# A change to a kernel

A Trainium2 kernel in Tile. Each change is traced through the code before it is run; then its result is given, and at the end why.

## The inputs

The reference program's inputs, by name, type and shape:

~~~text
L0_attn_a_x: float32 [4, 512, 256]
L0_attn_a_qkv_w: float32 [16, 48]
L0_attn_a_conv_w0: float32 [8, 1, 3, 3]
L0_attn_a_conv_b0: float32 [8]
L0_attn_a_conv_w1: float32 [8, 1, 3, 3]
L0_attn_a_conv_b1: float32 [8]
L0_attn_a_proj_w: float32 [16, 16]
L0_attn_a_proj_b: float32 [16]
L0_attn_a_ln_w: float32 [16]
L0_attn_a_ln_b: float32 [16]
L0_attn_b_w_qkv: float32 [768, 256]
L0_attn_b_b_qkv: float32 [768]
L0_ffn_gate_W_packed: int32 [2048, 128]
L0_ffn_gate_scales: float32 [2048, 8]
L0_ffn_up_W_packed: int32 [2048, 128]
L0_ffn_up_scales: float32 [2048, 8]
L0_ffn_down_W_packed: int32 [256, 1024]
L0_ffn_down_scales: float32 [256, 64]
~~~

## The kernel

This version passes the check below. Parts that the changes do not touch are left out, as marked.

~~~python
from contextlib import ExitStack
import numpy as np
import concourse.bass as bass
import concourse.tile as tile
from concourse import mybir
from concourse.masks import make_identity
from concourse._compat import with_exitstack
F32 = mybir.dt.float32
F16 = mybir.dt.float16
I32 = mybir.dt.int32
AF = mybir.ActivationFunctionType
ALU = mybir.AluOpType
AX = mybir.AxisListType
P = 128
B, H, W = 4, 512, 256
C = 16
HEADS, HD = 16, 16
# ... lines 18 to 20 left out
MASK = -1e30
# ... lines 22 to 51 left out
):
    nc = tc.nc
    PE_ONLY = {mybir.EngineType.PE}
    const = ctx.enter_context(tc.tile_pool(name="const", bufs=1, side="left"))
    wpool = ctx.enter_context(tc.tile_pool(name="wffn", bufs=1, side="left"))
    side = ctx.enter_context(tc.tile_pool(name="ps2", bufs=2, space=bass.MemoryType.PSUM))
# ... lines 58 to 61 left out
    def one(name):
        return single.tile([P, 512], F32, tag="one", name=name)
# ... lines 64 to 67 left out
    X = [const.tile([P, 4, W], F32, name=f"X{b}") for b in range(B)]
# ... lines 69 to 72 left out
    def inv_root(dst, var, scale=1.0):
        n = dst.shape[-1]
        nc.gpsimd.tensor_scalar(dst, var, scale, EPS, ALU.mult, ALU.add)
        nc.gpsimd.tensor_tensor(dst, dst, mhalf[:, 0:n], ALU.pow)
    def newton_root(y, var, t, scale):
        nc.vector.tensor_scalar(var, var, scale, EPS, ALU.mult, ALU.add)
        nc.vector.tensor_scalar(y.bitcast(I32), var.bitcast(I32), -0.5, float(0x5F3759DF), ALU.mult, ALU.add)
        for _ in range(3):
# ... lines 81 to 86 stand in the diff
        nc.gpsimd.dma_start(out=wrep, in_=qkv_w.unsqueeze(0).broadcast_to([8, C, 48]))
        sh = aw.tile([P, 3, 8], F32, name="sh")
        nc.gpsimd.dma_start(out=sh, in_=shift)
        cw = aw.tile([P, 2, 3, 3, 8], F32, name="cw")
        for k, src in enumerate((conv_w0, conv_w1)):
# ... lines 92 to 94 left out
        prep = aw.tile([P, C], F32, name="prep")
        nc.gpsimd.dma_start(out=prep, in_=proj_w.unsqueeze(0).broadcast_to([8, C, C]))
        ones = aw.tile([C, P], F32, name="ones")
        nc.vector.memset(ones, 1.0)
        halves = aw.tile([P, 64, 2], F32, name="halves")
        iv = ident.rearrange("p (n t) -> p n t", t=2)
        nc.vector.tensor_tensor(halves[:, :, 0], iv[:, :, 0], iv[:, :, 1], ALU.add)
        nc.vector.tensor_scalar(halves[:, :, 0], halves[:, :, 0], 0.5, None, ALU.mult)
        nc.vector.tensor_copy(halves[:, :, 1], halves[:, :, 0])
        sel = aw.tile([P, 8, 2, 32], F32, name="sel")
        nc.gpsimd.memset(sel, 0.0)
        for hf in range(2):
            nc.gpsimd.tensor_copy(
                sel.rearrange("p q h (i t) -> p q h i t", t=2)[:, :, hf, :, hf],
                ident.rearrange("p (i q) -> p q i", q=8),
            )
        c.update(halves=halves.rearrange("p n t -> p (n t)"), sel=sel)
        yield c
        pm = aw.tile([P, 1], F32, name="pm")
        nc.vector.tensor_reduce(pm, prep, AX.X, ALU.add)
        nc.vector.tensor_scalar(pm, pm, 1.0 / C, None, ALU.mult)
        nc.vector.tensor_scalar(prep, prep, pm, None, ALU.subtract)
        yield c
        behind = last_on(mybir.EngineType.Pool).name
        lnw = aw.tile([P, C], F32, name="lnw")
        queue_behind(nc.gpsimd.dma_start(out=lnw, in_=ln_w.broadcast_to([P, C])), behind)
        lnb = aw.tile([P, 4], F32, name="lnb")
        for c4 in range(4):
# ... lines 123 to 126 left out
            queue_behind(ins, behind)
        cbcol = aw.tile([C, 1], F32, name="cbcol")
        for k in range(2):
# ... lines 130 to 132 left out
            queue_behind(ins, behind)
        pbrow = aw.tile([1, C], F32, name="pbrow")
        queue_behind(nc.gpsimd.dma_start(out=pbrow, in_=proj_b), behind)
        c.update(lnb=lnb)
        odd = aw.tile([P, 2], F32, name="odd")
        nc.vector.tensor_reduce(odd, sh[:, 1, :].rearrange("p (r t) -> p t r", t=2), AX.X, ALU.add)
        bw = aw.tile([P, 96], F32, name="bw")
        nc.vector.tensor_tensor(
            bw[:, 0:64].rearrange("p (e t) -> p e t", t=2), bcast(odd, 1, 32), bcast(wrep[:, 0:32], 2, 2), ALU.mult
        )
        for g in (4, 5):
            nc.vector.tensor_tensor(
                bw[:, 16 * g : 16 * g + 16].rearrange("p (t d) -> p t d", d=8),
                bcast(odd, 2, 8), bcast(wrep[:, 8 * g : 8 * g + 8], 1, 2), ALU.mult,
            )
        wc = aw.tile([P, 2, 3, 8], F32, name="wc")
        nc.vector.tensor_tensor(wc[:, 0], cw[:, 0, 1, :, :], bcast(wrep[:, 32:40], 1, 3), ALU.mult)
        nc.vector.tensor_tensor(wc[:, 1], cw[:, 1, :, 1, :], bcast(wrep[:, 40:48], 1, 3), ALU.mult)
        taps = aw.tile([P, 3, 2, 8], F32, name="taps")
        for t in range(3):
            nc.vector.tensor_tensor(taps[:, t], bcast(odd, 2, 8), bcast(wc[:, 1, 2 - t, :], 1, 2), ALU.mult)
        bl = aw.tile([P, 8, 8], F32, name="bl")
# ... lines 155 to 180 left out
    def window_load(a2, b, eng=None):
        xa = a2.tile([P, 8, P], F32, tag="xa", name=f"xa{b}")
        for s in range(8):
            (nc.sync if s % 2 == 0 else eng or nc.sync).dma_start(
                out=xa[:, s, :],
                in_=x[b].rearrange("(i s r) (h w) -> s i (r h) w", s=8, r=4, h=2)[s],
            )
        return xa
    def rows_shift(c, b):
        for i in range(4):
            nc.scalar.activation(X[b][:, i], X[b][:, i], AF.Identity, bias=c["lnb"][:, i : i + 1])
    def rows_load(b):
        nc.sync.dma_start(out=X[b], in_=x[b].rearrange("(i p) w -> p i w", p=P))
    def window_front(a1, a2, c, b, y, state):
        mean = a1.tile([P, 8], F32, tag="mean", name=f"mean{b}")
        off = a1.tile([P, 8], F32, tag="off", name=f"off{b}")
        rs = a1.tile([P, 8], F32, tag="rs", name=f"rsa{b}")
        mv = a1.tile([P, 8, 2], F32, tag="mv", name=f"mva{b}")
        def over_halves(n, src):
            ps = pair(f"pm{b}_{n}")[:, 0] if b in (1, 2) else one(f"pm{b}_{n}")
# ... lines 201 to 203 left out
        if b in (1, 2):
            junk = a1.tile([P, P], F32, tag="junk", name=f"junka{b}")
# ... lines 206 to 222 left out
            nc.gpsimd.tensor_tensor(mean, mean, rs, ALU.mult)
            yield 3.0
        else:
            for s in range(8):
                st = a2.tile([P, 6], F32, tag="st", name=f"sta{b}_{s}")
# ... lines 228 to 230 left out
            if b == 0:
                busy(8)
            mm = over_halves(0, mv.rearrange("p s t -> p (s t)")).rearrange("p (s t) -> p s t", t=2)
            nc.vector.tensor_tensor(off, mv[:, :, 0], mm[:, :, 0], ALU.subtract)
            nc.vector.tensor_tensor(off, off, off, ALU.mult)
            nc.vector.scalar_tensor_tensor(off, off, EPS, mm[:, :, 1], ALU.add, ALU.add)
# ... lines 237 to 239 left out
            behind = last_on(mybir.EngineType.DVE).name
            ins = nc.vector.scalar_tensor_tensor(mean, mm[:, :, 0], -1.0, rs, ALU.mult, ALU.mult)
            if b > 1:
                queue_behind(ins, behind)
        for s in range(8):
            if b > 1 and s == 4:
                yield 2.5
            if b == 0 and (s % 2 or s == 6):
                nc.vector.tensor_scalar(
                    y[:, s, :], y[:, s, :], rs[:, s : s + 1], mean[:, s : s + 1], ALU.mult, ALU.add
                )
            else:
                nc.scalar.activation(
# ... lines 253 to 259 stand in the diff
            nc.tensor.transpose(ps[:, s // 4, (s % 4) * P : (s % 4 + 1) * P], y[:, s, :], ident)
        if b == 0:
            busy(2)
        yT = a1.tile([P, 8, P], F32, tag="yT", name=f"yT{b}")
# ... lines 264 to 269 left out
        state[b, "turned"] = True
        yield 1.5
        T = a2.tile([P, 2, 8, 4, 64], F32, tag="T", name=f"T{b}")
        state[b] = (y, T)
        def across():
            lp = one(f"lepe{b}")
# ... lines 276 to 278 left out
        for hf in range(2):
# ... lines 280 to 291 left out
            for s in range(max(lo - 1, 0), min(hi + 1, 7) + 1):
                t0, t1 = max(0, lo - s + 1), min(3, hi + 2 - s)
                at = 384 + 16 * (s - 1 - lo)
                for r in range(4):
                    nc.tensor.matmul(
                        pss[r // 2][:, r % 2, at + 16 * t0 : at + 16 * t1],
# ... lines 298 to 318 left out
    def busy(n, src=None):
        ps = fbank.tile([P, 512], F32, tag="ps", name=f"idle{n}")
        src = ident if src is None else src
        for _ in range(n):
            nc.tensor.matmul(ps[:, 0 : src.shape[-1]], ident, src, start=True, stop=True)
    def window_parts(a1, a2, c, b, state):
        y, T = state[b]
        att = a1.tile([P, 8, 8, C], F32, tag="att", name=f"att{b}")
        state[b] = (y, att)
        tmp, got, es = {}, {}, {}
        def half(hf):
# ... lines 330 to 335 left out
            return got[kind, br]
        def pile(dst, parts):
            for n, part in enumerate(parts):
                nc.tensor.matmul(dst, ident, part, start=n == 0, stop=n == len(parts) - 1)
# ... lines 340 to 347 stand in the diff
        def products(br, hf):
            t = a1.tile([P, 4, 8, 64], F32, tag="tmp", bufs=2, name=f"tq{b}_{br}_{hf}")
            if br == 0:
                ins = nc.vector.tensor_tensor(
                    t.rearrange("p s d (k q) -> p (s d) k q", k=8),
                    bcast(T[:, hf, 0].rearrange("p s (d q) -> p (s d) q", q=8), 2, 8),
                    bcast(T[:, hf, 2].rearrange("p s (d k) -> p (s d) k", k=8), 3, 8),
# ... lines 355 to 365 stand in the diff
            if hf == 0:
                got["sc", br] = a1.tile([P, 8, 64], F32, tag="sc", bufs=2, name=f"sc{b}_{br}")
            dst = got["sc", br][:, half(hf)]
            if br == 0:
# ... lines 370 to 380 left out
        def peak(br):
            sc = got["sc", br]
            mx = a1.tile([P, 64], F32, tag="mx", name=f"mx{b}_{br}")
            sx = sc
            if ("piled", br) in got:
                sx = a1.tile([P, 8, 64], F32, tag="sc", bufs=2, name=f"sx{b}_{br}")
            if br == 0:
# ... lines 388 to 397 stand in the diff
            return nc.scalar.activation(flat(e), got["sx", br], AF.Exp, scale=8.0 ** -0.5)
        def total_here(br):
# ... lines 400 to 405 stand in the diff
        def shares(br):
# ... lines 407 to 413 stand in the diff
            if br == 0:
                nc.vector.tensor_tensor(
                    t.rearrange("p w k (q d) -> p (w k) q d", d=8),
                    bcast(flat(e[:, half(hf)]), 2, 8).rearrange("p (n q) d -> p n q d", q=8),
                    bcast(T[:, hf, 4].rearrange("p w (k d) -> p (w k) d", d=8), 2, 8),
# ... lines 419 to 424 stand in the diff
                        t[:, half(kh)].rearrange("p k s (j d) -> p k (s j) d", d=8),
                        bcast(e[:, half(kh), half(hf)].rearrange("p k s j -> p k (s j)"), 3, 8),
# ... lines 427 to 442 stand in the diff
                got["va", br] = at
            dst = bank("va", br)[:, 256 * hf : 256 * hf + 256]
            own = T[:, hf, 7 - br]
            pile(dst, [part(k, k + 1)[:, :, 0] for k in range(8)] + [own])
        def take_piled(br, hfs):
            rows = slice(4 * hfs[0], 4 * hfs[-1] + 4)
            nc.scalar.copy(
                att[:, rows, :, 8 * br : 8 * br + 8],
                bank("va", br)[:, 64 * rows.start : 64 * rows.stop].rearrange("p (s j d) -> p s j d", j=8, d=8),
            )
        return dict(
            products=products, scores_here=scores_here, scores_piled=scores_piled, peak=peak, power=power,
            total_here=total_here, total_piled=total_piled, shares=shares, weighted=weighted,
            values_here=values_here, values_piled=values_piled, take_piled=take_piled,
        )
    def window_middle(a1, a2, c, b, state):
        w = window_parts(a1, a2, c, b, state)
        def late(br):
            behind = last_on(mybir.EngineType.Activation).name
            queue_behind(w["power"](br), behind)
        for br in range(2):
            for hf in range(2):
                ins = w["products"](br, hf)
                if br == 0:
                    queue_behind(ins, state[b - 1, "moved"] if hf == 0 else state[f"f{b - 1}"])
                w["scores_here"](br, hf)
                yield 4.6
            w["peak"](br)
            yield 1.4
        late(0)
        late(1)
        for br in range(2):
            w["total_here"](br)
            w["shares"](br)
# ... lines 477 to 490 stand in the diff
        ss = a1.tile([P, 2, 32], F32, tag="ss", name=f"ss{b}")
        prs = a1.tile([P, 4, 8, 64], F32, tag="tmp", bufs=2, name=f"prw{b}")
        prs = [prs[:, 2 * hf].rearrange("p a n -> p (a n)").rearrange("p (n c) -> p n c", c=C) for hf in range(2)]
        def project(hf):
            n = f"{b}_{hf}"
            pss = pair(f"aTp{n}")
            ps = pss[:, 0, :]
            for s in range(4):
                nc.tensor.transpose(ps[:, s * P : (s + 1) * P], attf[:, 4 * hf + s], ident)
            aT = a1.tile([P, 4, P], F32, tag="aT", name=f"aT{n}")
            nc.scalar.copy(aT.rearrange("p s q -> p (s q)"), ps)
            yield 1.2
            ps = pss[:, 1, :]
            for s in range(4):
                nc.tensor.matmul(ps[:, s * P : (s + 1) * P], aT[:, s, :], c["pw"], start=True, stop=True)
# ... lines 506 to 515 stand in the diff
            newton_root(root[:, 0], ss.rearrange("p a n -> p (a n)"), root[:, 1], 1.0 / C)
            zs = []
            for hf in range(2):
                pr = prs[hf]
                nc.vector.tensor_tensor(pr, pr, bcast(root[:, 0, 32 * hf : 32 * hf + 32], 2, C), ALU.mult)
                z = a2.tile([P, 4, 4, 4, 8], F32, tag="sq", name=f"z{b}_{hf}")
                ins = nc.vector.tensor_tensor(
                    z.rearrange("p c i s j -> p (s j) i c"),
                    pr.rearrange("p n (i c) -> p n i c", c=4),
                    y[:, 4 * hf : 4 * hf + 4].rearrange("p s (j i c) -> p (s j) i c", j=8, c=4),
                    ALU.add,
                )
                zs.append(z)
            state[b, "z"], state[b, "moved"] = zs, ins.ins.name
            yield 7.2
        def move():
            ps = state[b, "moving"] = pair(f"zp{b}")
            for hf in range(2):
                z = state[b, "z"][hf]
                for q in range(8):
                    for c4 in range(4):
                        nc.tensor.matmul(
                            ps[32 * c4 : 32 * c4 + 32, q // 4, (q % 4) * P : (q % 4 + 1) * P],
                            c["sel"][:, q, hf, :],
                            z[:, c4].rearrange("p i s j -> p (i s j)"),
                            start=hf == 0 and q % 4 == 0,
                            stop=hf == 1,
                            skip_group_check=True,
                        )
        def add():
            to = X[b].rearrange("p i (s q j) -> p (i s) q j", s=4, q=8)
            ins = nc.vector.tensor_tensor(
                to, to, state[b, "moving"].rearrange("p a n -> p (a n)").rearrange("p (q n j) -> p n q j", q=8, j=8), ALU.add
# ... lines 549 to 557 stand in the diff
            pk = take(I32, f"pk{n}", at < 6, 0)
            nc.sync.dma_start(out=pk, in_=src[:, cols])
            sb = take(F32, f"sb{n}", at < 6, 1)
            nc.sync.dma_start(out=sb, in_=scl[:, cols].unsqueeze(1).broadcast_to([8, 16, 512]))
            w = temp.tile([P, 512], I32, tag="dw", name=f"dw{n}")
            nc.vector.tensor_scalar(w, pk, 12, 0x000F0000, ALU.logical_shift_left, ALU.bitwise_and)
            yield 0.4
            nc.vector.scalar_tensor_tensor(w, pk, 15, w, ALU.bitwise_and, ALU.bitwise_or)
            yield 0.5
            v = pk
            nc.vector.scalar_tensor_tensor(v, w, 3, w, ALU.logical_shift_left, ALU.bitwise_or)
            yield 0.5
            nc.vector.tensor_scalar(
                v, v, 9, 0x8E008E00 - (1 << 32), ALU.logical_shift_left, ALU.bitwise_and
            )
            yield 0.4
            halves16 = v.bitcast(F16).rearrange("p (n t) -> p n t", t=2)
            for par in range(2):
                nc.vector.scalar_tensor_tensor(
                    Wf[name][par][q], halves16[:, :, par], 16384.0, sb, ALU.mult, ALU.mult
                )
                yield 0.55
    def norm_rows(pool, b, name, out, first=4.5, at_once=False, aside=None):
        xb = X[b]
        mv = pool.tile([P, 4, 2], F32, tag="mv", name=f"mv_{name}")
        def behind(ins):
            if at_once:
                queue_behind(ins, before)
        before = last_on(mybir.EngineType.DVE).name
        for i in range(4):
            st = pool.tile([P, 6], F32, tag="st", name=f"st_{name}_{i}")
            behind(nc.vector.bn_stats(st, xb[:, i, :]))
            nc.vector.bn_aggr(mv[:, i, :], st)
        rs = pool.tile([P, 4], F32, tag="rs", name=f"rs_{name}")
        if aside is None:
            inv_root(rs, mv[:, :, 1])
        else:
            nc.vector.tensor_scalar(rs, mv[:, :, 1], EPS, None, ALU.add)
            nc.gpsimd.tensor_tensor(rs, rs, mhalf[:, 0:4], ALU.pow)
        xT = pool.tile([P, 2, 512], F32, tag="xT", name=f"xT_{name}", bufs=3)
        if at_once:
            yield 1.0
        if aside is not None:
            aside()
        before = last_on(mybir.EngineType.DVE).name
        ps = None if at_once else pair(f"xTp_{name}")
        xns = []
        for i in range(4):
            xn = pool.tile([P, 2, P], F32, tag="xn", name=f"xn_{name}_{i}", bufs=4)
            ins = nc.vector.tensor_scalar(
# ... lines 608 to 612 left out
                ALU.mult,
            )
            behind(ins)
            state[name] = ins.ins.name
            xns.append(xn)
            if not at_once:
                yield first if i == 0 else 0.6
            elif i < 3:
                continue
            else:
                yield first
# ... lines 624 to 627 left out
        if aside is not None:
            nc.scalar.copy(xT[:, 0], ps[:, 0])
            nc.scalar.copy(xT[:, 1], ps[:, 1])
        else:
            nc.scalar.copy(xT, ps)
        out.append(xT)
        yield 1.3
# ... lines 635 to 645 stand in the diff
                        yield
                    nc.tensor.matmul(
                        pg, Wf["g"][par][q][:, o : o + P], xT[:, par, :], start=par == 0, stop=par == 1
                    )
                gs = pool.tile([P, 512], F32, tag="gs", name=f"gs_{name}_{n}")
                if tanh:
                    nc.scalar.copy(gs, pg)
                    g2 = pool.tile([P, 512], F32, tag="g2", name=f"g2_{name}_{n}")
                    nc.scalar.activation(g2, gs, AF.Square, scale=0.044715 ** 0.5)
                    nc.vector.scalar_tensor_tensor(g2, g2, 1.0, gs, ALU.add, ALU.mult)
                    nc.scalar.activation(g2, g2, AF.Tanh, scale=0.7978845608028654)
# ... lines 657 to 662 stand in the diff
                        yield
                    nc.tensor.matmul(
                        pu, Wf["u"][par][q][:, o : o + P], xT[:, par, :], start=par == 0, stop=par == 1
                    )
                it = ipool.tile([P, 512], F32, tag="it", name=f"it_{name}_{n}")
                if tanh:
# ... lines 669 to 681 stand in the diff
                        po[:, 0:W],
                        inter[k][:, i * P : (i + 1) * P],
                        Wf["d"][par][j // 2][:, (j % 2) * W : (j % 2 + 1) * W],
                        start=k == 0,
                        stop=k == 7,
                    )
                    if k % 2:
                        yield
# ... lines 690 to 696 stand in the diff
                        )
    def causal_consts(bc, c):
        wqk_t = bc.tile([P, 2, 2, HEADS, HD], F32, name="wqk_t")
        wv_t = bc.tile([P, 2, 256], F32, name="wv_t")
# ... lines 701 to 706 left out
        queue_behind(nc.vector.memset(mask, 0.0), state["f3"])
        nc.gpsimd.affine_select(
            out=mask[:, 384:512], in_=mask[:, 384:512], pattern=[[-1, P]], compare_op=ALU.is_ge,
            fill=MASK, base=0, channel_multiplier=1,
        )
        sq = bc.tile([P, 4, HEADS, 32], F32, name="sq")
        queue_behind(nc.vector.memset(sq, 0.0), state["f3"])
        sk = [bc.tile([P, HEADS, 32], F32, name=f"sk{i}") for i in range(2)]
        for t in sk:
            queue_behind(nc.vector.memset(t, 0.0), state["f3"])
            nc.vector.memset(t[:, :, HD : HD + 1], -1.0)
        V = bc.tile([P, 4, HEADS, 32], F32, name="V")
        queue_behind(nc.vector.memset(V, 0.0), state["f3"])
        nc.vector.memset(V[:, :, :, HD : HD + 1], 1.0)
        with tc.tile_pool(name="prep", bufs=1, side="left") as prep_pool:
# ... lines 722 to 731 left out
            for kind in range(2):
# ... lines 733 to 736 left out
                raw.append(w)
# ... lines 738 to 742 left out
            ps = one("ropeT")
# ... lines 744 to 752 left out
            ps = one("biasT")
# ... lines 754 to 756 left out
    def causal_attention(b1, b2, b4, c, b, xT):
# ... lines 758 to 760 left out
        def project(i):
            ps = pair(f"qkv_b{b}_{i}")
            rows = slice(i * P, (i + 1) * P)
            for par in range(2):
                nc.tensor.matmul(
                    ps[:, 0, :], xT[:, par, rows], c["wqk"][:, :, par], start=par == 0, stop=par == 1
                )
            for par in range(2):
                nc.tensor.matmul(
                    ps[:, 1, 0:256], xT[:, par, rows], c["wv"][:, par, :], start=par == 0, stop=par == 1
                )
            qb = b2.tile([P, 2, HEADS, HD], F32, tag="qb", name=f"qb{b}_{i}")
            nc.vector.tensor_tensor(qb.rearrange("p k h d -> p (k h d)"), ps[:, 0, :], c["bias"], ALU.add)
            nc.vector.tensor_tensor(
                v[:, i, :, 0:HD],
                ps[:, 1, 0:256].rearrange("p (h d) -> p h d", d=HD),
                c["bv"].rearrange("p (h d) -> p h d", d=HD),
                ALU.add,
            )
            for kind, dst in ((0, sq[:, i]), (1, sk[i % 2])):
                cos, sin = rt[:, 2 * kind, i, 0:HD], rt[:, 2 * kind + 1, i, 0:HD]
                turned = b4.tile([P, HEADS, 2, 8], F32, tag="turned", name=f"turned{b}_{i}_{kind}")
                for half in range(2):
                    nc.gpsimd.tensor_tensor(
                        turned[:, :, half],
                        qb[:, kind, :, 8 - 8 * half : 16 - 8 * half],
                        bcast(sin[:, 8 * half : 8 * half + 8], 1, HEADS),
                        ALU.mult,
                    )
                straight = b2.tile([P, HEADS, HD], F32, tag="straight", name=f"straight{b}_{i}_{kind}")
                nc.vector.tensor_tensor(straight, qb[:, kind], bcast(cos, 1, HEADS), ALU.mult)
                nc.vector.tensor_tensor(
                    dst[:, :, 0:HD], straight, turned.rearrange("p h a d -> p h (a d)"), ALU.add
                )
        def turn(i):
            rows = slice(i * P, (i + 1) * P)
            ps = pair(f"qkT{b}_{i}")
            for kind, src in ((0, sq[:, i]), (1, sk[i % 2])):
                flat = src.rearrange("p h d -> p (h d)")
                for g in range(4):
                    nc.tensor.transpose(ps[:, kind, g * P : (g + 1) * P], flat[:, g * P : (g + 1) * P], ident)
            nc.scalar.copy(qT[:, :, rows], ps[:, 0, :].rearrange("p (g q) -> p g q", g=4))
            nc.scalar.copy(kT[:, :, rows], ps[:, 1, :].rearrange("p (g q) -> p g q", g=4))
# ... lines 804 to 812 left out
        def maxima(g, tiles, key):
            pss = banks[key] = [pair(f"s{b}_{g}_{tiles[0]}_{k}") for k in range(2)]
            at = 0
# ... lines 816 to 829 left out
            def take(k):
# ... lines 831 to 853 left out
        def weights(g, tiles, key=None):
            at0 = 512 - sum(512 - kt * P for kt in tiles)
            pss = banks.pop(key) if key else [pair(f"sT{b}_{g}_{tiles[0]}_{k}") for k in range(2)]
            at = at0
# ... lines 858 to 870 left out
            def take(k):
                e = b4.tile([P, 2, 512], F32, tag="e", name=f"e{b}_{g}_{tiles[0]}_{k}")
                nc.scalar.activation(e[:, :, 0 : 512 - at0], pss[k][:, :, at0:512], AF.Exp)
                at = 0
# ... lines 875 to 884 left out
        def values(g, tiles):
            if tiles[0] == 0:
                outs[g] = one(f"o{b}_{g}")
            for kt in tiles:
                n = 512 - kt * P
                for hl in range(4):
                    h0 = 32 * hl
                    e, at = es[g, kt, hl // 2]
# ... lines 893 to 918 left out
        for tiles, us in (((3,), 3.6), ((2, 0), 3.8), ((1,), 3.4)):
# ... lines 920 to 958 left out
    def causal_end(b):
# ... lines 960 to 966 left out
        next(more, None)
        next(rows)
        yield next(more, 1.0)
        yield from more
        drain(rows)
    def weave(main, work, share):
        with tc.manual_schedule(engines=PE_ONLY):
            owed = 0.0
            for w in work:
                owed += w * share
                while owed >= 0.86:
                    owed -= 0.86
                    next(main, None)
            for _ in main:
                pass
    def queue_behind(ins, name):
        tc.add_manual_dep(
            ins.ins, name,
            mybir.DependencyInfo(mybir.DependencyClass.NoSync, mybir.DependencyReason.DATA),
            reason="issue order",
        )
    def last_on(engine):
        return next(i for i in reversed(nc.cur_bb.bb.instructions) if i.engine == engine)
    def until(work, state, b):
        while (b, "turned") not in state:
            w = next(work, None)
            if w is None:
                return
            yield w
    def drain(work):
        for _ in work:
            pass
# ... lines 999 to 1001 left out
    def along(work, other, n):
        for w in work:
            yield w + some(other, n)
        for w in other:
            yield w
    def some(work, n):
        return sum(next(work, 0.0) for _ in range(n))
    def between(work, other):
        for w in work:
            yield w
            next(other, None)
        yield from other
    def amid(work, other):
        due = next(other, None)
        for w in work:
            yield w
            if due is not None:
                due -= w + 1.5
                if due <= 0.0:
                    due = next(other, None)
                    yield 0.8
        while due is not None:
            yield due
            due = next(other, None)
    got, mine, state = [], [], {}
    with ExitStack() as left:
        aw = left.enter_context(tc.tile_pool(name="aw", bufs=1, side="left"))
        a1 = left.enter_context(tc.tile_pool(name="a1", bufs=1, side="left"))
        a2 = left.enter_context(tc.tile_pool(name="a2", bufs=2, side="left"))
        f1 = ctx.enter_context(tc.tile_pool(name="f1", bufs=2, side="right"))
        i1 = ctx.enter_context(tc.tile_pool(name="i1", bufs=10, side="right"))
        def take(dt, name, early, k):
# ... lines 1034 to 1052 stand in the diff
                rows_load(b)
            drain(front)
# ... lines 1055 to 1062 stand in the diff
            next(ahead)
            w["products"](1, 0)
            w["scores_piled"](1, 0)
            some(words, 2)
            w["peak"](0)
            w["power"](0)
            next(ahead)
            w["products"](1, 1)
            w["scores_piled"](1, 1)
            w["total_here"](0)
            w["shares"](0)
            w["weighted"](0, 0)
            next(ahead)
            w["peak"](1)
            w["power"](1)
            w["values_piled"](0, 0)
            w["weighted"](0, 1)
            w["values_piled"](0, 1)
            w["total_here"](1)
            next(ahead)
            rows_shift(wconst, 0)
            w["shares"](1)
            w["weighted"](1, 0)
            w["values_piled"](1, 0)
            w["weighted"](1, 1)
            w["take_piled"](0, (0, 1))
            w["take_piled"](1, (0,))
            project, turn, move, add = window_back(a1, a2, wconst, 0, state)
# ... lines 1091 to 1097 stand in the diff
            next(first)
# ... lines 1099 to 1104 stand in the diff
            some(words, 3)
            move()
            after = [last_on(mybir.EngineType.SP)]
            add()
            drain(ahead)
            busy(4, wconst["sel"].rearrange("p q h n -> p (q h n)"))
            drain(norm_rows(f1, 0, "f0", got, aside=lambda: some(words, 3)))
            del state["due"]
# ... lines 1113 to 1123 stand in the diff
            yield from between(scaled(middle, (0.79, 1.24, 1.22)[b - 1]), until(other, state, b + 1))
            project, turn, move, add = window_back(a1, a2, wconst, b, state)
            for hf in range(2):
                yield from project(hf)
            wait = sum(turn())
            if b + 1 < B:
                next(other)
                wait = 3.5
            yield wait
            move()
            yield 0.9
            add()
            if b + 1 < B:
                yield 1.4
                drain(other)
            yield from norm_rows(f1, b, f"f{b}", got, 7.5)
# ... lines 1140 to 1146 stand in the diff
    def passes():
        yield from ffn(f1, i1, 3, got[3], "f3", True, False)
        for b in range(3):
            yield from ffn(f1, i1, b, got2[b], f"s{b}", True, True)
    def beside_causal():
        yield from causal_consts(bc, cc)
        b1 = ctx.enter_context(tc.tile_pool(name="b1", bufs=1, side="left"))
        b2 = ctx.enter_context(tc.tile_pool(name="b2", bufs=2, side="left"))
        b4 = ctx.enter_context(tc.tile_pool(name="b4", bufs=4, side="left"))
        other = norm_rows(f1, 1, "b1", mine, 5.0, True)
        for b in range(B):
            work = scaled(causal_attention(b1, b2, b4, cc, b, mine[b]), 0.8 if b == 0 else 1.045)
            yield from amid(work, other)
            other = causal_end(b)
        yield from other
    weave(passes(), beside_causal(), 1.0)
    weave(ffn(f1, i1, 3, got2[3], "s3", False, True), iter(()), 1.0)
def _constants():
# ... lines 1165 to 1173 left out
    for half, sign in ((0, -1.0), (1, 1.0)):
        d = slice(8 * half, 8 * half + 8)
# ... lines 1176 to 1180 left out
def _lay_out(inp):
    asc = np.ascontiguousarray
    got = {n[3:]: np.asarray(v) for n, v in inp.items()}
    w = got["attn_b_w_qkv"].reshape(HEADS, 3, HD, W)
    bias = got["attn_b_b_qkv"].reshape(HEADS, 3, HD)
    turn = np.r_[8:16, 0:8]
    wqk = np.zeros((4, HEADS, 32, W), np.float32)
    bqk = np.zeros((4, HEADS, 32), np.float32)
    for kind in range(2):
        wqk[2 * kind, :, :HD] = w[:, kind]
        wqk[2 * kind + 1, :, :HD] = w[:, kind][:, turn]
        bqk[2 * kind, :, :HD] = bias[:, kind]
        bqk[2 * kind + 1, :, :HD] = bias[:, kind][:, turn]
# ... lines 1194 to 1221 left out
def kernel(**inputs):
# ... lines 1223 to 1230 left out
    for name, a in laid.items():
        arrays[f"in_{name}_dram"] = a
        args.append(nc.dram_tensor(f"in_{name}_dram", a.shape, _mybir.dt.from_np(a.dtype), kind="ExternalInput").ap())
    args.append(nc.dram_tensor("out_0_dram", (B, H, W), _mybir.dt.float32, kind="ExternalOutput").ap())
# ... lines 1235 to 1238 left out
~~~

## The check

Each version is built for the chip and then run in the instruction-level simulator with its race detector on. The run must end, and the outputs must be finite and agree with the reference within bounds. A version can fail by a data race, a semaphore race, a deadlock, NaN or inf, wrong values, a read of memory that it has not written, or a refusal by the build. The simulator fills memory that was never written with NaN and refuses most reads of bytes that still belong to an earlier tile. Tile gives a tile its slot at its first write; tiles of one tag take their slots in the order in which the code first writes them, while other ready work may be reordered; a deadlock over slots is found when the kernel is built.

## Change 1, to the kernel above

~~~diff
--- before.py
+++ after.py
@@ -81,6 +81,37 @@
             nc.vector.tensor_tensor(t, y, y, ALU.mult)
             nc.vector.scalar_tensor_tensor(t, t, -0.5, var, ALU.mult, ALU.mult)
             nc.vector.scalar_tensor_tensor(y, t, 1.5, y, ALU.add, ALU.mult)
+    class Pace:
+        def __init__(self):
+            self.pe = self.dve = 0.0
+            self.due, self.main, self.fill = [], iter(()), None
+        def push(self, do, us):
+            self.due.append((self.pe + us, do))
+        def one(self):
+            ready, do = self.due.pop(0)
+            do()
+            self.dve = max(self.dve, ready) + 0.6
+        def room(self, n=1):
+            while len(self.due) > n:
+                self.one()
+        def spend(self, us):
+            self.dve += us
+            while True:
+                if self.pe + 0.4 <= self.dve:
+                    next(self.main, None)
+                    self.pe += 0.86
+                elif self.due and self.due[0][0] <= self.dve:
+                    self.one()
+                else:
+                    break
+        def matmuls(self, us):
+            self.pe += us
+    pace = []
+    def paced(us):
+        if pace:
+            pace[0].spend(us)
+            if pace[0].fill is not None:
+                pace[0].fill()
     def window_consts(aw):
         c = {}
         wrep = aw.tile([P, 48], F32, name="wrep")
@@ -253,7 +284,7 @@
                     y[:, s, :], y[:, s, :], AF.Identity, bias=mean[:, s : s + 1], scale=rs[:, s : s + 1]
                 )
         if b == 0:
-            busy(8)
+            busy(12)
         yield 5.5 if b < 2 else 3.0
         ps = pair(f"yTp{b}")
         for s in range(8):
@@ -340,8 +371,10 @@
         def fold(part, dst, last):
             for n in (4, 2):
                 nc.vector.tensor_tensor(part(0, n), part(0, n), part(n, 2 * n), ALU.add)
+                paced(0.3 * n)
             if last is None:
                 nc.vector.tensor_tensor(dst, part(0, 1), part(1, 2), ALU.add)
+                paced(0.35)
             else:
                 nc.vector.tensor_tensor(part(0, 1), part(0, 1), part(1, 2), ALU.add)
                 nc.vector.tensor_tensor(dst, part(0, 1), last, ALU.add)
@@ -355,11 +388,13 @@
                     ALU.mult,
                 )
                 tmp["s", br, hf] = lambda d0, d1: t[:, :, d0:d1]
+                paced(2.2)
             else:
                 for sh in range(2):
                     ins = nc.vector.tensor_tensor(
                         t[:, :, half(sh)], bcast(T[:, sh, 1], 1, 4), bcast(T[:, hf, 3], 2, 4), ALU.mult
                     )
+                    paced(1.14)
                 tmp["s", br, hf] = lambda d0, d1: t.rearrange("p k s e -> p (k s) e")[:, :, 8 * d0 : 8 * d1]
             return ins
         def scores_here(br, hf):
@@ -388,10 +423,13 @@
                 sv, sxv = (t.rearrange("p s (k j) -> p s k j", k=8) for t in (sc, sx))
                 mv = mx.rearrange("p (s j) -> p s j", j=8)
                 nc.vector.tensor_reduce(mv, sv.rearrange("p s k j -> p s j k"), AX.X, ALU.max)
+                paced(1.0)
                 nc.vector.tensor_tensor(sxv, sv, bcast(mv, 2, 8), ALU.subtract)
             else:
                 nc.vector.tensor_reduce(mx, sc.rearrange("p k n -> p n k"), AX.X, ALU.max)
+                paced(1.0)
                 nc.vector.tensor_tensor(sx, sc, bcast(mx, 1, 8), ALU.subtract)
+            paced(0.6)
             got["sx", br] = sx.rearrange("p a n -> p (a n)")
         def power(br):
             e = es[br] = a2.tile([P, 8, 8, 8], F32, tag="ek", name=f"ek{b}_{br}")
@@ -400,6 +438,7 @@
             sm = got["sm", br] = a1.tile([P, 64], F32, tag="sm", name=f"sm{b}_{br}")
             order = "p s k j -> p s j k" if br == 0 else "p k s j -> p s j k"
             nc.vector.tensor_reduce(sm.rearrange("p (s j) -> p s j", j=8), es[br].rearrange(order), AX.X, ALU.add)
+            paced(1.0)
         def total_piled(br):
             got["sm", br] = one(f"sm{b}_{br}")[:, 0:64]
             pile(got["sm", br], [es[br][:, :, k] if br == 0 else es[br][:, k] for k in range(8)])
@@ -407,7 +446,9 @@
             e = es[br]
             inv = a1.tile([P, 8, 8], F32, tag="inv", name=f"inv{b}_{br}")
             nc.vector.reciprocal(inv.rearrange("p s j -> p (s j)"), got["sm", br])
+            paced(0.5)
             nc.vector.tensor_tensor(e, e, bcast(inv, 2, 8) if br == 0 else bcast(inv, 1, 8), ALU.mult)
+            paced(0.6)
         def weighted(br, hf):
             e = es[br]
             t = a1.tile([P, 4, 8, 64] if br == 0 else [P, 8, 4, 64], F32, tag="tmp", bufs=2, name=f"tv{b}_{br}_{hf}")
@@ -419,6 +460,7 @@
                     ALU.mult,
                 )
                 tmp["v", br, hf] = lambda k0, k1: t[:, :, k0:k1]
+                paced(2.2)
             else:
                 for kh in range(2):
                     nc.vector.tensor_tensor(
@@ -427,16 +469,19 @@
                         bcast(T[:, kh, 5], 2, 4).rearrange("p k s (j d) -> p k s j d", d=8),
                         ALU.mult,
                     )
+                    paced(1.14)
                 tmp["v", br, hf] = lambda k0, k1: t[:, k0:k1].rearrange("p k s n -> p s k n")
         def values_here(br, hf):
             dst = att[:, half(hf), :, 8 * br : 8 * br + 8]
             part = tmp["v", br, hf]
             for n in (4, 2, 1):
                 nc.vector.tensor_tensor(part(0, n), part(0, n), part(n, 2 * n), ALU.add)
+                paced(0.07 + 0.27 * n)
             nc.vector.tensor_tensor(
                 dst, part(0, 1)[:, :, 0].rearrange("p s (j d) -> p s j d", d=8),
                 T[:, hf, 7 - br].rearrange("p s (j d) -> p s j d", d=8), ALU.add
             )
+            paced(0.35)
         def values_piled(br, hf, at=None):
             part = tmp["v", br, hf]
             if at is not None:
@@ -477,14 +522,8 @@
             yield 2.3
             for hf in range(2):
                 w["weighted"](br, hf)
-                if b == 1 and br == 1 and hf == 0:
-                    yield 4.0
-                    w["values_piled"](br, hf, one(f"va{b}"))
-                    w["take_piled"](br, (hf,))
-                    yield 1.0
-                else:
-                    w["values_here"](br, hf)
-                    yield 5.1
+                w["values_here"](br, hf)
+                yield 5.1
     def window_back(a1, a2, c, b, state):
         y, att = state[b]
         attf = att.rearrange("p s j c -> p s (j c)")
@@ -506,10 +545,13 @@
             yield 0.0
             pr = a2.tile([P, 32, C], F32, tag="pr", name=f"pr{n}")
             nc.vector.tensor_tensor(pr, ps.rearrange("p (n c) -> p n c", c=C), bcast(c["pb"], 1, 32), ALU.add)
+            paced(0.6)
             sq = a2.tile([P, 32, C], F32, tag="sq", name=f"sqa{n}")
             nc.scalar.activation(sq, pr, AF.Square)
             nc.vector.tensor_tensor(prs[hf], pr, bcast(c["lnw"], 1, 32), ALU.mult)
+            paced(0.6)
             nc.vector.tensor_reduce(ss[:, hf], sq, AX.X, ALU.add)
+            paced(0.6)
             yield 1.8
         def turn():
             root = a1.tile([P, 2, 64], F32, tag="root", name=f"root{b}")
@@ -549,9 +591,10 @@
             )
             state["due"] = ins.ins.name
         return project, turn, move, add
+    WORDS = ("g0", "u0", "g1", "u1", "d0", "d1", "g2", "u2", "g3", "u3", "d2", "d3")
     def dequant(take, temp):
         mats = {"g": (gate_p, gate_s), "u": (up_p, up_s), "d": (down_p, down_s)}
-        for at, n in enumerate(("g0", "u0", "g1", "u1", "d0", "d1", "g2", "u2", "g3", "u3", "d2", "d3")):
+        for at, n in enumerate(WORDS):
             name, q = n[0], int(n[1])
             src, scl = mats[name]
             cols = slice(q * 512, (q + 1) * 512)
@@ -635,11 +678,14 @@
     def behind_due(ins):
         if "due" in state:
             queue_behind(ins, state["due"])
-    def ffn(pool, ipool, b, xT, name, tanh, last):
+    def ffn(pool, ipool, b, xT, name, tanh, last, later=None):
         for half in range(2):
             inter = []
             for n in range(8 * half, 8 * half + 8):
                 q, o = n // 4, (n % 4) * P
+                if later:
+                    later.room()
+                    later.want(f"g{q}")
                 pg = fbank.tile([P, 512], F32, tag="ps", name=f"pg_{name}_{n}")
                 for par in range(2):
                     if par:
@@ -657,6 +703,9 @@
                 else:
                     nc.scalar.activation(gs, pg, AF.Gelu_apprx_tanh)
                 yield
+                if later:
+                    later.room()
+                    later.want(f"u{q}")
                 pu = fbank.tile([P, 512], F32, tag="ps", name=f"pu_{name}_{n}")
                 for par in range(2):
                     if par:
@@ -669,13 +718,21 @@
                     gu = pool.tile([P, 512], F32, tag="gu", name=f"gu_{name}_{n}")
                     nc.vector.scalar_tensor_tensor(gu, pu, 0.5, gs, ALU.mult, ALU.mult)
                     nc.vector.scalar_tensor_tensor(it, g2, 1.0, gu, ALU.add, ALU.mult)
+                elif later:
+                    later.push(lambda it=it, pu=pu, gs=gs: nc.vector.tensor_tensor(it, pu, gs, ALU.mult), 1.3)
                 else:
                     behind_due(nc.vector.tensor_tensor(it, pu, gs, ALU.mult))
                 inter.append(it)
                 yield
             for i in range(4):
+                if later:
+                    later.room()
                 po = fbank.tile([P, 512], F32, tag="ps", name=f"po_{name}_{half}_{i}")
                 for k in range(8):
+                    if later and i == 0 and k == 6:
+                        later.room(0)
+                    if later and i == 0 and k % 4 == 0:
+                        later.want(f"d{2 * half + k // 4}")
                     n = 8 * half + k
                     j, par = n // 2, n % 2
                     nc.tensor.matmul(
@@ -690,7 +747,12 @@
                 parts = 2 if b == B - 1 and last and half == 1 and i == 3 else 1
                 for n in range(parts):
                     at = slice(n * W // parts, (n + 1) * W // parts)
-                    behind_due(nc.vector.tensor_tensor(X[b][:, i, at], po[:, at], X[b][:, i, at], ALU.add))
+                    def put(i=i, at=at, po=po):
+                        return nc.vector.tensor_tensor(X[b][:, i, at], po[:, at], X[b][:, i, at], ALU.add)
+                    if later:
+                        later.push(put, 0.4)
+                    else:
+                        behind_due(put())
                     if last and half == 1:
                         (nc.scalar if n else nc.sync).dma_start(
                             out=out[b, i * P : (i + 1) * P, at], in_=X[b][:, i, at]
@@ -1034,19 +1096,24 @@
             pool, tag = (i1, "it") if early else (f1, ("g2", "gu")[k])
             return pool.tile([P, 512], dt, tag=tag, name=name)
         xa = window_load(a2, 0, nc.scalar)
-        made = window_consts(aw)
-        words = dequant(take, a1)
+        consts = window_consts(aw)
+        made = [0]
+        def counted():
+            for w in dequant(take, a1):
+                made[0] += 1
+                yield w
+        words = counted()
         with tc.manual_schedule(
             engines={mybir.EngineType.PE, mybir.EngineType.DVE, mybir.EngineType.Activation}
         ):
-            wconst = next(made)
+            wconst = next(consts)
             front = window_front(a1, a2, wconst, 0, xa, state)
             next(front)
-            next(made)
+            next(consts)
             next(front)
-            next(made)
+            next(consts)
             some(front, 2)
-            some(words, 6)
+            some(words, 7)
             some(front, 3)
             ahead = window_front(a1, a2, wconst, 1, window_load(a2, 1), state)
             for b in range(B):
@@ -1055,8 +1122,8 @@
             w = window_parts(a1, a2, wconst, 0, state)
             w["products"](0, 0)
             w["scores_piled"](0, 0)
-            next(made)
-            some(words, 1)
+            next(consts)
+            some(words, 3)
             next(ahead)
             w["products"](0, 1)
             w["scores_piled"](0, 1)
@@ -1091,7 +1158,7 @@
             first, second = project(0), project(1)
             next(first)
             w["values_here"](1, 1)
-            next(made)
+            next(consts)
             some(words, 1)
             next(first)
             next(second)
@@ -1099,6 +1166,7 @@
             next(second)
             next(second)
             some(ahead, 2)
+            busy(4, wconst["sel"].rearrange("p q h n -> p (q h n)"))
             for b in range(1, B):
                 rows_shift(wconst, b)
             drain(turn())
@@ -1113,11 +1181,89 @@
         after += [last_on(eng) for eng in (mybir.EngineType.DVE, mybir.EngineType.Activation)]
         for ins in after:
             left.enter_context(tc.issue_after(ins))
+        def first_slot():
+            run = Pace()
+            run.main = ffn(f1, i1, 0, got[0], "f0", False, False, later=run)
+            xa = window_load(a2, 2)
+            other = window_front(a1, a2, wconst, 2, xa, state)
+            w = window_parts(a1, a2, wconst, 1, state)
+            first_made = made[0]
+            def pieces(n, us=0.6):
+                for _ in range(n):
+                    if next(words, None) is not None:
+                        run.spend(us)
+            def fill():
+                while made[0] - first_made < min(0.8 * run.dve - 4.0, 46):
+                    pieces(1)
+            def want(name):
+                while made[0] < 6 * WORDS.index(name) + 6:
+                    next(words)
+                    run.dve += 0.6
+            run.want = want
+            def step():
+                if (2, "turned") not in state:
+                    next(other)
+            pace.append(run)
+            run.fill = fill
+            for br in range(2):
+                for hf in range(2):
+                    w["products"](br, hf)
+                    w["scores_here"](br, hf)
+                    step()
+                w["peak"](br)
+                step()
+            behind = last_on(mybir.EngineType.Activation).name
+            queue_behind(w["power"](0), behind)
+            queue_behind(w["power"](1), last_on(mybir.EngineType.Activation).name)
+            pieces(4)
+            project, turn, move, add = window_back(a1, a2, wconst, 1, state)
+            first, second = project(0), project(1)
+            for br in range(2):
+                w["total_here"](br)
+                w["shares"](br)
+                step()
+                for hf in range(2):
+                    w["weighted"](br, hf)
+                    if (br, hf) == (1, 1):
+                        next(first)
+                        run.matmuls(0.9)
+                    w["values_here"](br, hf)
+                    step()
+                    if (br, hf) == (1, 0):
+                        next(first)
+                        run.matmuls(0.5)
+            next(second)
+            run.matmuls(0.5)
+            run.fill = None
+            next(first, None)
+            next(second)
+            run.matmuls(0.9)
+            pieces(2)
+            next(second, None)
+            next(second, None)
+            next(other)
+            run.matmuls(3.7)
+            drain(turn())
+            run.spend(6.2)
+            move()
+            run.matmuls(3.8)
+            pieces(72)
+            run.spend(max(0.0, run.pe - run.dve))
+            add()
+            run.spend(1.2)
+            drain(other)
+            run.matmuls(2.5)
+            for _ in norm_rows(f1, 1, "f1", got, aside=lambda: run.spend(2.0)):
+                run.spend(0.45)
+            run.room(0)
+            pace.clear()
+            for _ in run.main:
+                pass
+            run.room(0)
+            del state["due"]
         def beside_window(b):
             middle = window_middle(a1, a2, wconst, b, state)
             other = iter(())
-            if b == 1:
-                middle = along(middle, words, 4)
             if b + 1 < B:
                 xa = window_load(a2, b + 1)
                 other = window_front(a1, a2, wconst, b + 1, xa, state)
@@ -1140,7 +1286,9 @@
             del state["due"]
             if b == 3:
                 yield from norm_rows(f1, 0, "b0", mine, 0.4)
-        for b in range(3):
+        with tc.manual_schedule(engines={mybir.EngineType.PE, mybir.EngineType.DVE}):
+            first_slot()
+        for b in range(1, 3):
             weave(ffn(f1, i1, b, got[b], f"f{b}", False, False), beside_window(b + 1), 1.0)
     bc = ctx.enter_context(tc.tile_pool(name="bc", bufs=1, side="left"))
     cc, got2 = {}, []
~~~

### Trace

**Step 1. The hunks, in order.**
- `Pace`, `pace` and `paced` are new; they hold Python bookkeeping with a queue of deferred emissions and no buffers.
- `busy(8)` becomes `busy(12)`, on fbank tag "ps".
- `paced(...)` calls are added in `fold`, `products`, `peak`, `total_here`, `shares`, `weighted`, `values_here` and `project`.
- `window_middle` loses its b == 1 branch (`one(f"va{b}")`, `take_piled`).
- `WORDS` names the dequant order.
- `ffn` gains `later`, with deferred `it` multiplies and `put` adds; it touches tags "ps", "gs" and "it".
- Setup renames the constants generator to `consts`, counts words in `made`, shifts word counts and adds `busy(4, sel)`.
- `first_slot` replaces window 1's weave, with PE and DVE under manual order; the later loop starts at b = 1.

**Step 2. Names.** All five old `next(made)` calls now read `next(consts)`. `Pace.one` is a method and leaves the function `one` alone. `run.want` and `run.fill` are set before any `spend`, so before `ffn` first runs. `pace` is empty in setup, so `paced` does nothing there, and `pace.clear()` silences it for windows 2 and 3.

**Step 3. Can a weight be read before it is dequantised?** Each matrix yields six times, each yield after its instruction, and `made` rises before it is passed on. Setup takes 7+3+2+1+3+3 = 19, so g0, u0 and g1 are complete and u1 has its first step.
- `want("g0")` needs 6 and `want("u1")` needs 24, so 5 more are drawn if the count is still 19.
- `want("d0")` at k = 0 needs 30, and `want("d1")` at k = 4 needs 36.
- The last, "d3", needs 6·11+6 = 72, which is the total.

The matmul reads `Wf["d"][par][j // 2]`, where j // 2 = n // 4 = 2·half + k // 4, exactly the name wanted. Every write is emitted ahead of its reader. `next(words)` is not called past 72, so no StopIteration escapes into `ffn`.

**Step 4. Can `fill` loop for ever or re-enter a generator?** It stops at 46 new words, and 72−19 = 53 exist. `fill` calls `run.spend`, not `paced`. `spend` advances `main`; inside it `want` draws `words`, which is suspended at that moment, and `room` only emits DVE instructions. No generator is entered twice.

**Step 5. Is `it` read before its deferred write?** At n = 7 the `room()` before `pu` leaves at most it6 queued, and the push makes it two. At i = 0 `room()` emits it6; at k = 6 `later.room(0)` emits it7. The matmuls for k = 0..5 read tiles written earlier, and k = 6 and 7 follow the flush. Half 1 repeats this with put3 at the head of the queue. The lambdas bind `it`, `pu`, `gs`, `po`, `i` and `at` as defaults, so no late binding picks up another tile.

**Step 6. Do the deferred reads exhaust slots?** The fbank depth stands in left-out lines, so the worst plausible case is two. pg0 takes A and pu0 takes B, with mult0 queued. pg1 takes A after gelu0; pu1 takes A after gelu1, since B is still held. Before pg2, `room()` sees [mult0, mult1] and emits mult0, freeing B. For the adds, `room()` before po2 emits put0, leaving po1 alone live. So two suffice. "gs" has f1's 2 buffers: at gelu2 only gs1 is pending, which fits.

Tag "it" has 10 slots. At most 8 products live beside one dequant pair `pk`, `sb`: 8+2 = 10. d1's pair is emitted after d0's last read. Words from index 6 on use "g2" and "gu", which `ffn` leaves unused with `tanh` False. That count is exact and needs no later instruction to free a slot.

**Step 7. Window 1 tiles.** `window_back` is called early, but `prs` gets its "tmp" slot only at its first write, in the third step of `project(0)`, after `values_here(1, 1)` is emitted. `project(0)` transposes `attf[:, 0:4]`; its first step runs after `values_here(1, 0)`, when both branches of half 0 are written. `next(second)` follows `values_here(1, 1)`, so half 1 is complete too. Removing `take_piled` loses no bytes, because `values_here` writes the same `att` slice.

**Step 8. Pairs of banks.** `side` has two slots. aTp1_0 and aTp1_1 overlap; all `step()` calls precede the second. Both third steps, which hold the last readers, are emitted before `next(other)` builds window 2's T, if window 2 has turned by then. Twelve steps are available, and the printed front has a handful of yields. `move()` and `add()` come before `drain(other)`, the same relative order as in `beside_window`. The left-out yields of the front are the one unseen part.

**Step 9. Could manual DVE order make a cycle?** A deferred multiply sits in DVE order after its `pu` and gelu were emitted, and PE waits only for DVE instructions already emitted. Every data dependency points backwards in code order. The NoSync edge on `w["power"](0)` also points back.

**Step 10. State keys.** Window 2 reads `state[1, "moved"]`, set by `drain(turn())`, and `state["f1"]`, set by `norm_rows`. `state["due"]` is set by `add()` and deleted once. `got[1]` is appended before the b = 1 `ffn`, and `pieces(72)` has drained the words.

**Step 11. Operands.** The deferred multiply and the add each read one PSUM tensor on VectorE; the Trainium skill's PSUM page allows at most one. `busy(4, sel)` writes 512 fp32 columns, one bank, from a `sel` filled earlier.

**Step 12. Weighing.** No fault was found. The riskiest new access is the matmul on the last `it` tile, closed by `later.room(0)` at k == 6; next is the ten-slot "it" count. What doubt is left lies in slot order in the left-out front lines. The forecast is a pass.

Verdict before the run: it passes the check (chance of passing: 82 in 100).

### Result

The version passed the check.

## Why change 1 passed

A near version read memory that it had not written, or went out of bounds:

~~~text
RuntimeError: Attempt to read data for sbuf tensor u0_3_92 (id: 23) accessed memory that's uninitialized
~~~

From that version to this one (the hunks that bear on the fault; 3 others are left out):

~~~diff
--- before.py
+++ after.py
@@ -592,7 +592,8 @@
             state["due"] = ins.ins.name
         return project, turn, move, add
+    WORDS = ("g0", "u0", "g1", "u1", "d0", "d1", "g2", "u2", "g3", "u3", "d2", "d3")
     def dequant(take, temp):
         mats = {"g": (gate_p, gate_s), "u": (up_p, up_s), "d": (down_p, down_s)}
-        for at, n in enumerate(("g0", "u0", "g1", "u1", "d0", "d1", "g2", "u2", "g3", "u3", "d2", "d3")):
+        for at, n in enumerate(WORDS):
             name, q = n[0], int(n[1])
             src, scl = mats[name]
@@ -685,4 +686,5 @@
                 if later:
                     later.room()
+                    later.want(f"g{q}")
                 pg = fbank.tile([P, 512], F32, tag="ps", name=f"pg_{name}_{n}")
                 for par in range(2):
@@ -704,4 +706,5 @@
                 if later:
                     later.room()
+                    later.want(f"u{q}")
                 pu = fbank.tile([P, 512], F32, tag="ps", name=f"pu_{name}_{n}")
                 for par in range(2):
@@ -729,4 +732,6 @@
                     if later and i == 0 and k == 6:
                         later.room(0)
+                    if later and i == 0 and k % 4 == 0:
+                        later.want(f"d{2 * half + k // 4}")
                     n = 8 * half + k
                     j, par = n // 2, n % 2
@@ -1092,15 +1097,20 @@
             return pool.tile([P, 512], dt, tag=tag, name=name)
         xa = window_load(a2, 0, nc.scalar)
-        made = window_consts(aw)
-        words = dequant(take, a1)
+        consts = window_consts(aw)
+        made = [0]
+        def counted():
+            for w in dequant(take, a1):
+                made[0] += 1
+                yield w
+        words = counted()
         with tc.manual_schedule(
             engines={mybir.EngineType.PE, mybir.EngineType.DVE, mybir.EngineType.Activation}
         ):
-            wconst = next(made)
+            wconst = next(consts)
             front = window_front(a1, a2, wconst, 0, xa, state)
             next(front)
-            next(made)
+            next(consts)
             next(front)
-            next(made)
+            next(consts)
             some(front, 2)
             some(words, 7)
@@ -1178,16 +1188,17 @@
             other = window_front(a1, a2, wconst, 2, xa, state)
             w = window_parts(a1, a2, wconst, 1, state)
-            made = [0]
-            def pieces(n):
+            first_made = made[0]
+            def pieces(n, us=0.6):
                 for _ in range(n):
                     if next(words, None) is not None:
-                        made[0] += 1
-                        run.spend(0.6)
+                        run.spend(us)
             def fill():
-                while made[0] < min(0.65 * run.dve + 1.0, 46):
-                    n = made[0]
+                while made[0] - first_made < min(0.8 * run.dve - 4.0, 46):
                     pieces(1)
-                    if made[0] == n:
-                        break
+            def want(name):
+                while made[0] < 6 * WORDS.index(name) + 6:
+                    next(words)
+                    run.dve += 0.6
+            run.want = want
             def step():
                 if (2, "turned") not in state:
~~~

The version holds because every gate, up and down weight block is dequantised in emitted code before a matmul reads it. Deps follow the order in which instructions are emitted, so a matmul emitted before the write of its weight has no writer to wait for.

`first_slot` lets `spend` run the feed-forward stage ahead on an estimated clock while `fill` issues dequant words on another estimate. `later.want(f"u{q}")` ties them: it draws `next(words)` until `made[0]` reaches `6 * WORDS.index(name) + 6`. Six yields a matrix make that exact: g0 needs 6, u3 60, d3 72. Setup has drawn 19 (7+3+2+1+3+3).

The near version lacked all three `want` calls and trusted `0.65 * run.dve + 1.0`. Its message reports an uninitialized read of `u0_3_92`, likely `Wf["u"][0][3]`, the u3 block first used at n = 12. If its setup also drew 19 words, which the printed hunks do not fully show, the cap of 46 on `fill` allowed 19+46 = 65, enough for 60, so pacing rather than the cap likely let PE get ahead. The new rate, `0.8 * run.dve - 4.0`, is still only an estimate; the new rate without `want` was not run. The rule comes from the code and the message.

On a chip. No chip run of this version is shown, and a pass in the simulator leaves that open.

The trace in hindsight. The forecast was right. Step 3 decided it: it tied each `want` name to the block the matmul reads and counted words. Recounted, 19 drawn in setup, u1 at 24, d0 at 30, d1 at 36 and d3 at 72 all hold, as do the 12 steps of step 8 and the five renamed calls of step 2. Step 12 ranked the last `it` tile as the riskiest access, whereas the near version broke at the weights step 3 had closed. Step 6 assumed the fbank depth, and step 8 rested on left-out lines for the front's yields and for `pair`; the pass settles both for the simulator.

To carry over. When a change interleaves a producer generator and a consumer generator by estimated times, check that each consumer's own producer steps are emitted first, and recount the steps for each name.
